# A change to a kernel

A Trainium2 kernel in raw Bass. Each change is traced through the code before it is run; then its result is given, and at the end why.

## The inputs

The reference program's inputs, by name, type and shape:

~~~text
L0_attn_a_hidden_states: float32 [8, 1024, 256]
L0_attn_a_mu_x: float32 [256]
L0_attn_a_W_x1: float32 [160, 256]
L0_attn_a_W_x2: float32 [256, 160]
L0_attn_a_x_bias: float32 [5, 256]
L0_attn_a_W_r: float32 [128, 256]
L0_attn_a_W_k: float32 [128, 256]
L0_attn_a_W_v: float32 [256, 256]
L0_attn_a_W_g: float32 [256, 256]
L0_attn_a_A_w: float32 [64, 256]
L0_attn_a_B_w: float32 [128, 64]
L0_attn_a_b_w: float32 [128]
L0_attn_a_bonus: float32 [4, 32]
L0_attn_a_gn_weight: float32 [256]
L0_attn_a_gn_bias: float32 [256]
L0_attn_a_W_o: float32 [256, 256]
L0_attn_b_Wqkv: float32 [256, 768]
L0_attn_b_bqkv: float32 [768]
L0_attn_b_Wout: float32 [256, 256]
L0_attn_b_bout: float32 [256]
L0_ffn_fast_b: float32 [16, 16]
L0_ffn_w_fc: float32 [1024, 256]
L0_ffn_w_proj: float32 [256, 1024]
L0_ffn_u: float32 [1024, 16]
L0_ffn_v: float32 [16, 256]
L0_ffn_gate: float32 []
~~~

## The kernel

This version passes the check below. Parts that the changes do not touch are left out, as marked.

~~~python
import math
from contextlib import ExitStack
import numpy as np
from concourse import mybir
# ... lines 5 to 10 stand in the diff
P = 128
BATCH, SEQ, DIM = 8, 1024, 256
KT = DIM // P
TOKENS = BATCH * SEQ
BANK = 512
CHUNK = BANK
CT = CHUNK // P
CHUNKS = TOKENS // CHUNK
EPS = 1e-5
HEADS_A, KD, VD, LOWRANK, GATERANK, MIXES = 4, 128, 256, 32, 64, 5
HK, HV = KD // HEADS_A, VD // HEADS_A
SUB = 32
# ... lines 23 to 30 stand in the diff
HEADS, HD, GROUP = 16, 16, 4
GROUPS = HEADS // GROUP
# ... lines 33 to 42 left out
    return [(2 * float(m), 2.0 ** (int(e) - 1)) for m, e in zip(mantissa, exponent)]
def constants():
# ... lines 45 to 54 stand in the diff
    i, j = np.arange(QB)[:, None], q[None, :] // P
    sign, near = np.where(i == j, np.where(i < CT, -1, 1), np.sign(i - j)), np.arange(P)
    c["c_qrows"] = np.concatenate([(picked * (q % P))[1:QB - 1], picked])
    c["c_krows"] = np.ones((STACK - SHIFTROW, SEQ))
    c["c_kbias"] = np.concatenate([-power * sign[1:QB - 1], power * (sign * (q % P) - P * np.abs(i - j))], 1)
    short = np.minimum(0, 2 * (near[None, :] - near[:, None]))
# ... lines 61 to 69 left out
class Ring:
    def __init__(self, places, free):
        self.places, self.free, self.taken, self.at = places, [free] * len(places), 0, {}
    def take(self, name, used_up):
        i = self.taken % len(self.places)
        self.taken += 1
        self.at[name] = self.places[i]
        before, self.free[i] = self.free[i], used_up
        return self.places[i], before
# ... lines 79 to 95 left out
def recurrent_mixer(nc, banks, x_in, x_out, d):
    with nc.cleanup_on_exit(), ExitStack() as ctx:
# ... lines 98 to 104 stand in the diff
        w_r, w_k = sb("w_r", [P, KT, KD]), sb("w_k", [P, KT, KD])
        w_v, w_g, w_o = sb("w_v", [P, KT, VD]), sb("w_g", [P, KT, VD]), sb("w_o", [P, KT, DIM])
        w_a, w_b = sb("w_a", [P, KT, GATERANK]), sb("w_b", [GATERANK, KD])
        b_w, bonus = sb("b_w", [P, 1]), sb("bonus", [P, 1])
        gn_w, gn_b = sb("gn_w", [P, KT]), sb("gn_b", [P, KT])
        v_mean, by_head = sb("v_mean", [P, KT * HEADS_A]), sb("by_head", [P, HEADS_A])
# ... lines 111 to 114 left out
        xn_t = [sb(f"xn_t{i}", [P, KT, 1 + CHUNK]) for i in range(2)]
        deltas = [sb(f"delta{i}", [P, KT, CHUNK]) for i in range(2)]
# ... lines 117 to 119 left out
        gate_low = sb("gate_low", [GATERANK, CHUNK])
        decay = [sb(f"decay{i}", [P, 2 * CHUNK]) for i in range(2)]
        q = [sb(f"q{i}", [P, CHUNK]) for i in range(2)]
        k = [sb(f"k{i}", [P, CHUNK]) for i in range(2)]
        q_up = [[q[i]] + [sb(f"q_up{i}_{l}", [P, CHUNK]) for l in range(1, TREE + 1)] for i in range(2)]
        k_up = [[k[i]] + [sb(f"k_up{i}_{l}", [P, CHUNK]) for l in range(1, TREE + 1)] for i in range(2)]
        offset = np.cumsum([0] + [CHUNK >> l for l in range(TREE + 1)]).tolist()
# ... lines 127 to 133 stand in the diff
        spread_state = [sb(f"spread_state{i}", [P, HEADS_A, HV]) for i in range(2)]
        o_bufs = [sb(f"o{i}", [P, CT, VD]) for i in range(2)]
# ... lines 136 to 142 stand in the diff
        summed, headed = sem("summed"), sem("headed")
        stats_made, moments = sem("stats_made"), sem("moments")
        eps_added, norm_scale = sem("eps_added"), sem("norm_scale")
        xn_made = sem("xn_made")
        xn_turned, xt_made = sem("xn_turned"), sem("xt_made")
        carried = sem("carried")
# ... lines 149 to 163 stand in the diff
        o_squared, o_power, o_eps, o_rstd = sem("o_squared"), sem("o_power"), sem("o_eps"), sem("o_rstd")
        o_scaled, o_gated = sem("o_scaled"), sem("o_gated")
        o_turned, o_t_made = sem("o_turned"), sem("o_t_made")
        y_ready, y_added = sem("y_ready"), sem("y_added")
        ORDER = (1, 0, 2, 3, 4)
        MIXED = ((0, 0), (1, 0), (0, 1), (1, 1), (2, 0), (3, 0), (2, 1), (3, 1), (4, 0), (4, 1))
        SCALED = [max(i for i, (j, _) in enumerate(MIXED) if j == mix) + 1 for mix in range(MIXES)]
# ... lines 171 to 179 stand in the diff
            names = " ".join("abc"[:len(ap.shape) - 1])
            pairs = ap.rearrange(f"{names} (n two m) -> {names} n two m", two=2, m=1 << l)
            return pairs[:, :, 1, :] if len(ap.shape) == 2 else pairs[:, :, :, 1, :]
# ... lines 183 to 189 left out
        def tensor(pe):
            def normalize(c):
                xt = xn_t[c % 2]
# ... lines 193 to 199 stand in the diff
                            pe.wait_ge(xn_made, 4 * c + i + 1)
                        turn = pe.transpose(b[:, i * P:(i + 1) * P], xn[i][:, kt * P:(kt + 1) * P], ident[:, :])
                    turn.then_inc(xn_turned, 1)
                    if kt == 0:
                        yield
# ... lines 205 to 211 stand in the diff
                    pe.matmul(b[0:rows, :], w_x1[:, 0, m * P:m * P + rows], mixed_x[:, 0, :], start=True, stop=False)
                    pe.matmul(b[0:rows, :], w_x1[:, 1, m * P:m * P + rows], mixed_x[:, 1, :], start=False, stop=True).then_inc(z_ready, 1)
                    yield
            def prepare(c):
                par = c % 2
                z = zs[par]
                def mix_in(turn):
                    for i in (turn, turn + 1):
                        j, kt = MIXED[i]
# ... lines 221 to 241 stand in the diff
                            pe.matmul(out, mix(j)[:, 0, tok:tok + P], w[:, 0, :], start=True, stop=False)
                            last = pe.matmul(out, mix(j)[:, 1, tok:tok + P], w[:, 1, :], start=False, stop=True)
                        last.then_inc(ready, 1)
                        yield
                pe.wait_ge(z_made, 2 * c + 2)
                for turn in (0, 2, 4, 6):
                    mix_in(turn)
                    yield
# ... lines 250 to 256 stand in the diff
                project(w_r, 1, "r", (q_made, c + 1), r_ready)
                yield
                project(w_k, 2, "k", (k_made, c + 1), k_ready)
# ... lines 260 to 268 stand in the diff
                for _ in range(TREE - 4):
                    yield
            def recur(c):
                par = c % 2
                qs, ks = q_up[par], k_up[par]
                for tree in (tree_dve, tree_pool, tree_act):
                    pe.wait_ge(tree, TREE * (c + 1))
                pe.wait_ge(v_made, 2 * c + 2)
# ... lines 277 to 309 stand in the diff
                        r = h * HK
# ... lines 311 to 317 stand in the diff
                        pe.matmul(b[:, 0:VD], qs[TREE][:, tok:tok + P], spread_state[now][:, :, :].rearrange("p h n -> p (h n)"),
                                  start=True, stop=False)
                    pe.wait_ge(near_placed, t + 1)
                    for h in range(HEADS_A):
                        last = pe.matmul(b[:, h * HV:(h + 1) * HV], weights[:, h, :], v[par][:, i, h * HV:(h + 1) * HV],
# ... lines 323 to 332 left out
            def finish(c):
                o = o_bufs[c % 2]
                for _ in range(4):
# ... lines 336 to 342 stand in the diff
                    turn.then_inc(o_turned, 1)
# ... lines 344 to 350 stand in the diff
                    pe.matmul(b[:, 0:DIM], o_t[:, 1, i * P:(i + 1) * P], w_o[:, 1, :], start=False, stop=True).then_inc(y_ready, 1)
                    yield
            pe.wait_ge(first_in, 16 * FIRSTS)
            pe.wait_ge(zeroed, 1)
# ... lines 355 to 358 left out
        def scalar(act):
            def normalize(c):
                xt, z = xn_t[c % 2], zs[c % 2]
                yield
                yield
# ... lines 364 to 373 stand in the diff
                yield
                for m in range(2):
                    act.wait_ge(z_ready, 2 * c + m + 1)
# ... lines 377 to 383 stand in the diff
                    act.wait_ge(o_ready, CT * (c + 1))
                    act.wait_ge(state_made, CT * (c + 1))
            def prepare(c):
                par = c % 2
                dec = decay[par]
                levels = carry(c)
                for _ in range(4):
                    yield
# ... lines 392 to 414 stand in the diff
                for m in range(KT):
# ... lines 416 to 422 stand in the diff
            def carry(c):
                qs, ks = q_up[c % 2], k_up[c % 2]
                act.wait_ge(k_made, c + 1)
                for l in range(TREE):
                    blocks = lambda ap: ap.rearrange("p (n two m) -> p n two m", two=2, m=1 << l)
                    if l:
                        act.wait_ge(tree_dve, TREE * c + l)
                        act.wait_ge(tree_pool, TREE * c + l)
                        act.wait_ge(tree_act, TREE * c + l)
                    act.activation(blocks(qs[l + 1][:, :])[:, :, 0, :], blocks(qs[l][:, :])[:, :, 0, :], ACT.Copy)
                    act.activation(blocks(ks[l + 1][:, :])[:, :, 1, :], blocks(ks[l][:, :])[:, :, 1, :],
                                   ACT.Copy).then_inc(tree_act, 1)
                    yield
            def recur(c):
                par, o = c % 2, o_bufs[c % 2]
# ... lines 438 to 463 stand in the diff
                    if i + 1 < CT:
# ... lines 465 to 468 left out
            def finish(c):
                o = o_bufs[c % 2]
                act.wait_ge(o_made, CT * (c + 1))
# ... lines 472 to 474 left out
                for _ in range(4):
# ... lines 476 to 482 stand in the diff
            act.wait_ge(first_in, 16 * FIRSTS)
            act.wait_ge(zeroed, 1)
# ... lines 485 to 488 left out
        def vector(dve):
            def normalize(c):
                par, x = c % 2, xs[c % X_BUFS]
                xt, delta = xn_t[par], deltas[par]
# ... lines 493 to 506 left out
                for i in range(CT):
                    dve.tensor_scalar(xn[i][:, :], x[:, i, :], mean_var[:, i, 0:1], norm_rstd[:, i:i + 1],
                                      ALU.subtract, ALU.mult).then_inc(xn_made, 1)
                yield
                yield
                yield
# ... lines 513 to 519 stand in the diff
                    dve.wait_ge(z_ready, 2 * c)
                for kt in range(KT):
                    last = dve.scalar_tensor_tensor(out=mixed_x[:, kt, :], in0=delta[:, kt, :], scalar=mu_x[:, kt:kt + 1],
                                                    in1=xt[:, kt, 1:], op0=ALU.mult, op1=ALU.add)
                last.then_inc(mixed_x_made, 1)
                yield
                yield
# ... lines 527 to 541 stand in the diff
                yield
                for _ in range(2):
                    next(levels)
                    yield
# ... lines 546 to 552 stand in the diff
                yield from levels
            def carry(c):
                qs, tots = q_up[c % 2], totals[c % 2]
                dve.wait_ge(q_made, c + 1)
                dve.wait_ge(decay_made, 2 * c + 2)
                if c >= 2:
                    dve.wait_ge(o_ready, CT * (c - 1))
                    dve.wait_ge(state_made, CT * (c - 1))
                for l in range(TREE):
                    blocks = lambda ap: ap.rearrange("p (n two m) -> p n two m", two=2, m=1 << l)
                    tot = tots[l].rearrange("p (n two) -> p n two", two=2)
                    if l:
                        dve.wait_ge(tree_act, TREE * c + l)
                        dve.wait_ge(tree_dve, TREE * c + l)
                    dve.tensor_tensor(blocks(qs[l + 1][:, :])[:, :, 1, :], blocks(qs[l][:, :])[:, :, 1, :],
                                      spread(tot[:, :, 0], 1 << l), ALU.mult)
                    dve.tensor_tensor(tots[l + 1], tot[:, :, 0], tot[:, :, 1], ALU.mult).then_inc(tree_dve, 1)
                    yield
            def recur(c):
                par = c % 2
# ... lines 573 to 596 stand in the diff
                        dve.wait_ge(state_spread, t)
                    if t % QB == 0:
                        dve.tensor_copy(then[:, :], kv[:, 0:HV]).then_inc(state_made, 1)
                    else:
                        dve.scalar_tensor_tensor(out=then[:, :], in0=now[:, :], scalar=totals[par][TREE][:, i:i + 1],
                                                 in1=kv[:, 0:HV], op0=ALU.mult, op1=ALU.add).then_inc(state_made, 1)
# ... lines 603 to 610 left out
            def finish(c):
# ... lines 612 to 615 left out
                dve.tensor_reduce(rstd[:, :], groups(o_sq), axis=AX.X, op=ALU.add).then_inc(o_power, 1)
# ... lines 617 to 619 left out
                dve.tensor_tensor(groups(o[:, :, :]), groups(o[:, :, :]), spread(rstd[:, :], HV), ALU.mult).then_inc(o_scaled, 1)
                for _ in range(4):
# ... lines 622 to 631 stand in the diff
                dve.wait_ge(summed, 1)
                dve.tensor_scalar(v_mean[:, :], v_mean[:, :], 1.0 / HV, None, ALU.mult).then_inc(summed, 1)
                dve.wait_ge(summed, 2)
                dve.tensor_tensor(heads, heads, spread(v_mean[:, :], HV), ALU.subtract).then_inc(readied, 1)
# ... lines 636 to 641 left out
            dve.wait_ge(zeroed, 1)
# ... lines 643 to 646 left out
        def gpsimd(pool):
            def normalize(c):
                xt = xn_t[c % 2]
# ... lines 650 to 652 left out
                pool.tensor_scalar(norm_rstd[:, :], mean_var[:, :, 1], EPS, None, ALU.add).then_inc(eps_added, 1)
                pool.wait_ge(eps_added, c + 1)
                pool.tensor_tensor(norm_rstd[:, :], norm_rstd[:, :], minus_half[:, :], ALU.pow).then_inc(norm_scale, 1)
                yield
# ... lines 657 to 663 stand in the diff
                    pool.wait_ge(xt_made, 2 * c)
                    pool.tensor_copy(xt[:, :, 0:1], xn_t[1 - c % 2][:, :, CHUNK:CHUNK + 1]).then_inc(carried, 1)
                for _ in range(4):
# ... lines 667 to 676 stand in the diff
            def carry(c):
                qs, ks, tots = q_up[c % 2], k_up[c % 2], totals[c % 2]
                pool.wait_ge(k_made, c + 1)
                pool.wait_ge(decay_made, 2 * c + 2)
                if c >= 2:
                    pool.wait_ge(o_ready, CT * (c - 1))
                for l in range(TREE):
                    blocks = lambda ap: ap.rearrange("p (n two m) -> p n two m", two=2, m=1 << l)
                    tot = tots[l].rearrange("p (n two) -> p n two", two=2)
                    if l:
                        pool.wait_ge(tree_act, TREE * c + l)
                        pool.wait_ge(tree_dve, TREE * c + l)
                        pool.wait_ge(tree_pool, TREE * c + l)
# ... lines 690 to 692 left out
                    pool.tensor_tensor(blocks(ks[l + 1][:, :])[:, :, 0, :], blocks(ks[l][:, :])[:, :, 0, :],
                                       spread(tot[:, :, 1], 1 << l), ALU.mult).then_inc(tree_pool, 1)
                    yield
            def recur(c):
                yield
                for i in range(CT):
# ... lines 699 to 701 left out
                    pool.wait_ge(state_made, t + 1)
                    if t:
                        pool.wait_ge(o_ready, t)
                    pool.tensor_tensor(spread_state[(t + 1) % 2][:, :, :], state[(t + 1) % 2][:, :].unsqueeze(1).to_broadcast([P, HEADS_A, HV]),
                                       spread(by_head[:, :], HV), ALU.mult).then_inc(state_spread, 1)
                    yield
            def finish(c):
                yield
                pool.wait_ge(o_power, c + 1)
                pool.tensor_scalar(rstd[:, :], rstd[:, :], 1.0 / HV, EPS, ALU.mult, ALU.add).then_inc(o_eps, 1)
# ... lines 712 to 715 left out
                pool.wait_ge(o_t_made, 2 * c + 2)
                pool.wait_ge(gated, 2 * c + 2)
                pool.tensor_tensor(o_t[:, :, :], o_t[:, :, :], gate[c % 3][:, :, :], ALU.mult).then_inc(o_gated, 1)
# ... lines 719 to 723 left out
            pool.memset(half[:, :], -0.5).then_inc(zeroed, 1)
            pool.wait_ge(zeroed, 1)
# ... lines 726 to 729 left out
        def sync(sp):
# ... lines 731 to 736 left out
            def store(c):
                sp.wait_ge(y_added, CT * (c + 1))
# ... lines 739 to 741 left out
            sp.dma_start(ident[:, :], d["c_ident"]).then_inc(first_in, 16)
            sp.dma_start(mu_x[:, :], d["mu_x"]).then_inc(first_in, 16)
            again = slice((MIXES - 1) * LOWRANK, MIXES * LOWRANK)
            sp.dma_start(w_x1[:, :, 0:MIXES * LOWRANK], tiled(d["W_x1"])).then_inc(first_in, 16)
            sp.dma_start(w_x1[:, :, MIXES * LOWRANK:], tiled(d["W_x1"][:, again])).then_inc(first_in, 16)
# ... lines 747 to 749 left out
            sp.dma_start(w_x2[LOWRANK:2 * LOWRANK, MIXES - 1, :], d["W_x2"][again, :]).then_inc(weights_in, 16)
            sp.dma_start(x_bias[:, :, :], d["x_bias"]).then_inc(weights_in, 16)
# ... lines 752 to 754 left out
            sp.dma_start(b_w[:, :], column(d["b_w"])).then_inc(weights_in, 16)
            sp.dma_start(bonus[:, :], column(d["bonus"].rearrange("h k -> (h k)"))).then_inc(weights_in, 16)
            sp.dma_start(mask[:, :], d["c_mask"]).then_inc(weights_in, 16)
# ... lines 758 to 773 left out
def feed_forward(nc, banks, x_in, x_out, d, tag, prepared):
    with nc.cleanup_on_exit(), ExitStack() as ctx:
        sb = lambda n, s, dt=F32: ctx.enter_context(nc.sbuf_tensor(f"{tag}_{n}", s, dt))
        sem = lambda n: nc.alloc_semaphore(f"{tag}_{n}")
        COPIES = 3
        ROWS = COPIES * SUB
        X_BUFS = 5
        first_use = not prepared
        ident = sb("ident", [P, P])
# ... lines 783 to 788 left out
        if first_use:
            fc, proj = sb("fc", [P, HT, DIM]), sb("proj", [P, KT, HIDDEN])
            u, v, fast_b = sb("u", [P, HT, RANK]), sb("v", [RANK, DIM]), sb("fast_b", [RANK, RANK])
            gate, gate_fc = sb("gate", [P, 1]), sb("gate_fc", [P, HT])
            scale_proj = sb("scale_proj", [P, KT])
            upper, lower = sb("upper", [P, HT]), sb("lower", [P, HT])
# ... lines 795 to 814 left out
        low_ready, low_hi_made, low_made = sem("low_ready"), sem("low_hi_made"), sem("low_made")
        h_ready, relu_made, square_made = sem("h_ready"), sem("relu_made"), sem("square_made")
        r_hi_made, r_lo_made = sem("r_hi_made"), sem("r_lo_made")
        y_ready, y_scaled, y_added = sem("y_ready"), sem("y_scaled"), sem("y_added")
# ... lines 819 to 825 left out
        normal, high, back = ([banks[:, i, :] for i in r] for r in (range(2), range(2, 5), range(5, 8)))
# ... lines 827 to 836 left out
        def tensor(pe):
# ... lines 838 to 897 left out
            def up(c):
                x_hi, x_lo, low = x_hi_bufs[c % 2], x_lo_bufs[c % 2], low_bufs[c % 2]
# ... lines 900 to 910 left out
            def down(c):
                par = c % 2
# ... lines 913 to 932 left out
        def scalar(act):
# ... lines 934 to 944 left out
            def normalize(c):
                x_hi, low = x_hi_bufs[c % 2], low_bufs[c % 2]
# ... lines 947 to 981 left out
        def vector(dve):
# ... lines 983 to 1037 left out
            def normalize(c):
                x, x_hi, x_lo, low = xs[c % X_BUFS], x_hi_bufs[c % 2], x_lo_bufs[c % 2], low_bufs[c % 2]
# ... lines 1040 to 1070 left out
            def up(c):
                par = c % 2
# ... lines 1073 to 1181 left out
def attention(nc, banks, x_in, x_out, d):
    with nc.cleanup_on_exit(), ExitStack() as ctx:
        sb = lambda n, s, dt=F32: ctx.enter_context(nc.sbuf_tensor("b_" + n, s, dt))
        sem = lambda n: nc.alloc_semaphore("b_" + n)
        GW = GROUP * HD
        VW = HD + 1
        SLOT = P // GROUP
        SETS, X_BUFS = 3, 2
        ALL = BATCH * GROUPS
        PAIRS = GROUP // ROWGROUPS
        PARTS = P // STACK
        WIDTH = BANK // 2
        ident, halves = sb("ident", [P, P]), sb("halves", [P, PARTS, P], BF16)
# ... lines 1195 to 1242 left out
        y_ready, y_made, y_added, y_biased = sem("y_ready"), sem("y_made"), sem("y_added"), sem("y_biased")
# ... lines 1244 to 1301 left out
        def tensor(pe):
# ... lines 1303 to 1321 left out
            def make_values(b):
                xn_t = xn_ts[b % 2]
# ... lines 1324 to 1330 left out
            def make_stacks(g):
                b, hg = divmod(g, GROUPS)
                xn_t = xn_ts[b % 2]
# ... lines 1334 to 1365 left out
            def weigh(t, use, kb, part):
# ... lines 1367 to 1371 left out
                for i in range(GROUP):
                    last = pe.matmul(values[i * SLOT:i * SLOT + VW, cols], v[:, kb, hg * GROUP + i, :],
                                     p_t[(2 * t + i % 2) % P_BUFS][:, i // 2, cols], start=kb == 0 and part == 0, stop=kb == QB - 1 and part == 1,
                                     tile_position=(0, i * SLOT))
# ... lines 1376 to 1430 left out
            m, _ = misc.take(("bias",), (bias_made, 1))
# ... lines 1432 to 1436 left out
        def scalar(act):
            def normalize(b):
                xn_t = xn_ts[b % 2]
# ... lines 1440 to 1457 left out
            def make_stacks(g):
                hg = g % GROUPS
                for half in range(HALVES):
# ... lines 1461 to 1467 left out
                    act.activation(qk_hi[:, cols], m, ACT.Identity, bias=b_scaled[:, hg:hg + 1],
                                   scale=scale_qk[:, 0:1]).then_inc(qk_hi_made, 1)
                    act.activation(qk[:, cols], m, ACT.Identity, bias=b_scaled[:, hg:hg + 1],
                                   scale=scale_qk[:, 0:1]).then_inc(qk_made, 1)
# ... lines 1472 to 1600 left out
            dve.tensor_tensor(b_out[:, :], b_out[:, :], misc.at["bias",][:, 0:DIM], ALU.add).then_inc(bias_made, 1)
# ... lines 1602 to 1765 left out
def build(nc, d, out):
    with ExitStack() as ctx:
        banks = ctx.enter_context(nc.psum_tensor("banks", [P, 8, BANK], F32))
# ... lines 1769 to 1800 left out
~~~

## The check

Each version is built for the chip and then run in the instruction-level simulator with its race detector on. The run must end, and the outputs must be finite and agree with the reference within bounds. A version can fail by a data race, a semaphore race, a deadlock, NaN or inf, wrong values, a read of memory that it has not written, or a refusal by the build. The simulator fills memory that was never written with NaN and refuses most reads of bytes that still belong to an earlier tile.

## Change 1, to the kernel above

~~~diff
--- before.py
+++ after.py
@@ -5,6 +5,7 @@
 F32 = mybir.dt.float32
 BF16 = mybir.dt.bfloat16
 F32R = mybir.dt.float32r
+I32 = mybir.dt.int32
 ALU = mybir.AluOpType
 ACT = mybir.ActivationFunctionType
 AX = mybir.AxisListType
@@ -23,8 +24,7 @@
 BLOCK = 64
 NEARBY = 6
 LEVEL = [0] + [BLOCK + l * BLOCK // 2 for l in range(NEARBY)]
-MASKED = LEVEL[NEARBY - 1]
-LEVELS_ADDED = NEARBY - 2
+LEVELS_ADDED = NEARBY - 1
 TREE = 7
 HIDDEN, RANK = 1024, 16
 HT = HIDDEN // P
@@ -45,10 +45,9 @@
     c = {"c_ident": np.eye(P, dtype=np.float32)}
     s, t = np.arange(P)[:, None] % BLOCK, np.arange(BLOCK)[None, :]
     parts = [(s == t) | (s // 2 == t // 2) & (s % 2 == 0) & (t % 2 == 1)]
-    for level in range(1, NEARBY - 1):
+    for level in range(1, NEARBY):
         m = 1 << level
         parts.append(((s // (2 * m) == t // (2 * m)) & (s // m % 2 == 0))[:, t[0] // m % 2 == 1])
-    parts.append(s < BLOCK // 2)
     c["c_mask"] = np.concatenate(parts, 1).astype(np.float32)
     q, power = np.arange(SEQ), np.asarray([power for _, power in slopes()])[:, None, None]
     picked = (q[None, :] // P == np.arange(QB)[:, None]).astype(np.float32)
@@ -98,7 +97,8 @@
         sb = lambda n, s, dt=F32: ctx.enter_context(nc.sbuf_tensor("a_" + n, s, dt))
         sem = lambda n: nc.alloc_semaphore("a_" + n)
         X_BUFS = 5
-        ident, mask = sb("ident", [P, P]), sb("mask", [P, MASKED + 1])
+        ident, mask = sb("ident", [P, P]), sb("mask", [P, LEVEL[NEARBY]])
+        mask_bits = sb("mask_bits", [P, LEVEL[NEARBY]], I32)
         mu_x, x_bias = sb("mu_x", [P, KT]), sb("x_bias", [P, MIXES, KT])
         w_x1 = sb("w_x1", [P, KT, (MIXES + 1) * LOWRANK])
         w_x2 = sb("w_x2", [P, MIXES, DIM])
@@ -127,7 +127,7 @@
         totals = [[decay[i][:, offset[l]:offset[l + 1]] for l in range(TREE + 1)] for i in range(2)]
         v = [sb(f"v{i}", [P, CT, VD]) for i in range(2)]
         gate = [sb(f"gate{i}", [P, KT, CHUNK]) for i in range(3)]
-        masked = [sb(f"masked{i}", [P, HEADS_A, MASKED]) for i in range(2)]
+        masked = [sb(f"masked{i}", [P, HEADS_A, BLOCK]) for i in range(2)]
         pair = [sb(f"pair{i}", [P, HEADS_A, P]) for i in range(2)]
         k_tok = [sb(f"k_tok{i}", [P, P]) for i in range(2)]
         state = [sb(f"state{i}", [P, HV]) for i in range(2)]
@@ -136,7 +136,7 @@
         o_t = sb("o_t", [P, KT, CHUNK])
         o_sq = o_t[:, :, :].rearrange("p k (a n) -> p (k a) n", n=VD)
         rstd, half = sb("rstd", [P, CT * HEADS_A]), sb("half", [P, CT * HEADS_A])
-        products = banks[:, 4:8, :]
+        products = banks[:, 6:8, :].rearrange("p b (h n) -> p (b h) n", h=HEADS_A // 2)
         first_in, weights_in = sem("first_in"), sem("weights_in")
         x_in_sem, x_out_sem = [sem(f"x_in{i}") for i in range(X_BUFS)], [sem(f"x_out{i}") for i in range(X_BUFS)]
         zeroed, readied = sem("zeroed"), sem("readied")
@@ -149,15 +149,15 @@
         delta_made, mixed_x_made = sem("delta_made"), sem("mixed_x_made")
         z_ready, z_made = sem("z_ready"), sem("z_made")
         mu_ready, mu_scaled = sem("mu_ready"), sem("mu_scaled")
-        mix_made = sem("mix_made")
+        first_mixes, last_mixes = sem("first_mixes"), sem("last_mixes")
         low_ready, low_made, w_ready = sem("low_ready"), sem("low_made"), sem("w_ready")
         decay_made = sem("decay_made")
         r_ready, k_ready, q_made, k_made = sem("r_ready"), sem("k_ready"), sem("q_made"), sem("k_made")
         v_ready, v_made = sem("v_ready"), sem("v_made")
         g_ready, g_tanh, gated = sem("g_ready"), sem("g_tanh"), sem("gated")
         tree_dve, tree_pool, tree_act = sem("tree_dve"), sem("tree_pool"), sem("tree_act")
-        multiplied, k_turned = sem("multiplied"), sem("k_turned")
-        masked_made, halves_added, far_placed, k_tok_made = sem("masked_made"), sem("halves_added"), sem("far_placed"), sem("k_tok_made")
+        half_multiplied, multiplied, k_turned = sem("half_multiplied"), sem("multiplied"), sem("k_turned")
+        masked_made, far_placed, k_tok_made = sem("masked_made"), sem("far_placed"), sem("k_tok_made")
         levels_added, near_placed = sem("levels_added"), sem("near_placed")
         state_spread = sem("state_spread")
         kv_ready, state_made, o_ready, o_made = sem("kv_ready"), sem("state_made"), sem("o_ready"), sem("o_made")
@@ -171,9 +171,10 @@
         FIRSTS, WEIGHTS = 4, 6 + 1 + 6 + 4 + 2 * KT
         NORMALIZE, PREPARE, RECUR, FINISH = 7, 14, 8, 12
         Z_ROWS = (P, 2 * LOWRANK)
-        front = Ring([banks[:, 0, :], banks[:, 1, :]], (zeroed, 1))
-        back = Ring([banks[:, 2, :], banks[:, 3, :]], (zeroed, 1))
+        ring = Ring([banks[:, i, :] for i in range(6)], (zeroed, 1))
         mix = lambda j: mixes[j % (MIXES - 1)]
+        def mixed(c, j):
+            return (first_mixes, 2 * c + j + 1) if j < 2 else (last_mixes, 3 * c + j - 1)
         def mix_free(c, j):
             return ((g_ready, 2 * c), (r_ready, c), (k_ready, c), (v_ready, 2 * c), (low_ready, c + 1))[j]
         def upper(ap, l):
@@ -193,7 +194,7 @@
                 yield
                 yield
                 for kt in range(KT):
-                    b, (used, n) = front.take(("xt", c, kt), (xt_made, 2 * c + kt + 1))
+                    b, (used, n) = ring.take(("xt", c, kt), (xt_made, 2 * c + kt + 1))
                     pe.wait_ge(used, n)
                     for i in range(CT):
                         if kt == 0:
@@ -205,7 +206,7 @@
                 yield
                 yield
                 for m in range(2):
-                    b, (used, n) = front.take(("z", c, m), (z_made, 2 * c + m + 1))
+                    b, (used, n) = ring.take(("z", c, m), (z_made, 2 * c + m + 1))
                     pe.wait_ge(used, n)
                     pe.wait_ge(mixed_x_made, c + 1)
                     rows = Z_ROWS[m]
@@ -221,21 +222,21 @@
                         n = ORDER[j]
                         rows = slice((n * LOWRANK + (kt * LOWRANK if n == MIXES - 1 else 0)) % P, None)
                         rows = slice(rows.start, rows.start + LOWRANK)
-                        b, (used, value) = front.take(("mu", c, j, kt), (mu_scaled, 10 * c + i + 1))
+                        b, (used, value) = ring.take(("mu", c, j, kt), (mu_scaled, 10 * c + i + 1))
                         pe.wait_ge(used, value)
                         pe.matmul(b, w_x2[rows, n, kt * P:(kt + 1) * P], z[rows, n * LOWRANK // P, :],
                                   start=True, stop=True, tile_position=(rows.start, 0)).then_inc(mu_ready, 1)
                 def project(w, j, name, used_up, ready, rows=P):
-                    b, (used, n) = front.take((name, c), used_up)
+                    b, (used, n) = ring.take((name, c), used_up)
                     pe.wait_ge(used, n)
-                    pe.wait_ge(mix_made, MIXES * c + j + 1)
+                    pe.wait_ge(*mixed(c, j))
                     pe.matmul(b[0:rows, :], w[:, 0, :], mix(j)[:, 0, :], start=True, stop=False)
                     pe.matmul(b[0:rows, :], w[:, 1, :], mix(j)[:, 1, :], start=False, stop=True).then_inc(ready, 1)
                 def token_major(w, j, name, used_by, ready):
                     for h in range(2):
-                        b, (used, n) = front.take((name, c, h), (used_by, 2 * c + h + 1))
+                        b, (used, n) = ring.take((name, c, h), (used_by, 2 * c + h + 1))
                         pe.wait_ge(used, n)
-                        pe.wait_ge(mix_made, MIXES * c + j + 1)
+                        pe.wait_ge(*mixed(c, j))
                         for i in range(2):
                             tok = (2 * h + i) * P
                             out = b[:, i * VD:(i + 1) * VD]
@@ -250,7 +251,7 @@
                 project(w_a, 0, "low", (low_made, c + 1), low_ready, GATERANK)
                 mix_in(8)
                 yield
-                b, (used, n) = front.take(("w", c), (decay_made, 2 * c + 1))
+                b, (used, n) = ring.take(("w", c), (decay_made, 2 * c + 1))
                 pe.wait_ge(used, n)
                 pe.wait_ge(low_made, c + 1)
                 pe.matmul(b, w_b[:, :], gate_low[:, :], start=True, stop=True).then_inc(w_ready, 1)
@@ -260,9 +261,9 @@
                 yield
                 yield from token_major(w_v, 3, "v", v_made, v_ready)
                 for m in range(KT):
-                    b, (used, n) = front.take(("g", c, m), (gated, 2 * c + m + 1))
+                    b, (used, n) = ring.take(("g", c, m), (gated, 2 * c + m + 1))
                     pe.wait_ge(used, n)
-                    pe.wait_ge(mix_made, MIXES * c + 5)
+                    pe.wait_ge(*mixed(c, 4))
                     pe.matmul(b, w_g[:, 0, m * P:(m + 1) * P], mix(4)[:, 0, :], start=True, stop=False)
                     pe.matmul(b, w_g[:, 1, m * P:(m + 1) * P], mix(4)[:, 1, :], start=False, stop=True).then_inc(g_ready, 1)
                     yield
@@ -277,33 +278,37 @@
                 def pair_products(i):
                     tok, t = i * P, CT * c + i
                     if t:
-                        pe.wait_ge(halves_added, t)
+                        pe.wait_ge(levels_added, LEVELS_ADDED * t)
                         pe.wait_ge(far_placed, t)
-                    for l in range(NEARBY):
-                        kk, qq = ks[l], qs[l]
+                    for heads in ((0, 2), (1, 3)):
+                        for l in range(NEARBY):
+                            for at in range(0, P, BLOCK):
+                                now = slice(tok + at, tok + at + BLOCK)
+                                for h in heads:
+                                    r = slice(h * HK, (h + 1) * HK)
+                                    out, moving = products[at:at + BLOCK, h, LEVEL[l]:LEVEL[l + 1]], qs[l][r, now]
+                                    if l:
+                                        out, moving = out.rearrange("p (n m) -> p n m", m=1 << l), upper(moving, l)
+                                    pe.matmul(out, ks[l][r, now], moving, start=True, stop=True, tile_position=(h * HK, at))
                         for at in range(0, P, BLOCK):
-                            now = slice(tok + at, tok + at + BLOCK)
-                            for h in range(HEADS_A):
+                            late = tok + BLOCK + at // 2
+                            for h in heads:
                                 r = slice(h * HK, (h + 1) * HK)
-                                out, moving = products[at:at + BLOCK, h, LEVEL[l]:LEVEL[l + 1]], qq[r, now]
-                                if l:
-                                    out, moving = out.rearrange("p (n m) -> p n m", m=1 << l), upper(moving, l)
-                                pe.matmul(out, kk[r, now], moving, start=True, stop=True, tile_position=(h * HK, at))
-                    for h in range(HEADS_A):
-                        r = slice(h * HK, (h + 1) * HK)
-                        last = pe.matmul(products[0:BLOCK, h, LEVEL[NEARBY]:LEVEL[NEARBY] + BLOCK],
-                                         ks[NEARBY][r, tok:tok + BLOCK], qs[NEARBY][r, tok + BLOCK:tok + P],
-                                         start=True, stop=True, tile_position=(h * HK, 0))
+                                last = pe.matmul(products[at:at + BLOCK, h, LEVEL[NEARBY]:], ks[NEARBY][r, tok:tok + BLOCK],
+                                                 qs[NEARBY][r, late:late + BLOCK // 2], start=True, stop=True, tile_position=(h * HK, at))
+                        if heads[0] == 0:
+                            last.then_inc(half_multiplied, 1)
+                            b, (used, n) = ring.take(("k", c, i), (k_tok_made, t + 1))
+                            pe.wait_ge(used, n)
+                            pe.transpose(b[:, 0:P], ks[TREE][:, tok:tok + P], ident[:, :]).then_inc(k_turned, 1)
+                            pe.wait_ge(half_multiplied, t + 1)
                     last.then_inc(multiplied, 1)
-                    b, (used, n) = back.take(("k", c, i), (k_tok_made, t + 1))
-                    pe.wait_ge(used, n)
-                    pe.transpose(b[:, 0:P], ks[TREE][:, tok:tok + P], ident[:, :]).then_inc(k_turned, 1)
                 def advance(i):
                     tok, t = i * P, CT * c + i
                     fresh = t % QB == 0
                     now = t % 2
                     keys, weights = k_tok[t % 2], pair[t % 2]
-                    b, (used, n) = back.take(("kv", c, i), (state_made, t + 1))
+                    b, (used, n) = ring.take(("kv", c, i), (state_made, t + 1))
                     pe.wait_ge(used, n)
                     pe.wait_ge(k_tok_made, t + 1)
                     for h in range(HEADS_A):
@@ -311,7 +316,7 @@
                         last = pe.matmul(b[r:r + HK, 0:HV], keys[:, r:r + HK], v[par][:, i, h * HV:(h + 1) * HV],
                                          start=True, stop=True, tile_position=(0, r))
                     last.then_inc(kv_ready, 1)
-                    b, (used, n) = back.take(("o", c, i), (o_made, t + 1))
+                    b, (used, n) = ring.take(("o", c, i), (o_made, t + 1))
                     pe.wait_ge(used, n)
                     if not fresh:
                         pe.wait_ge(state_spread, t)
@@ -336,7 +341,7 @@
                     yield
                 pe.wait_ge(o_scaled, c + 1)
                 for kt in range(KT):
-                    b, (used, n) = back.take(("o_t", c, kt), (o_t_made, 2 * c + kt + 1))
+                    b, (used, n) = ring.take(("o_t", c, kt), (o_t_made, 2 * c + kt + 1))
                     pe.wait_ge(used, n)
                     for i in range(CT):
                         turn = pe.transpose(b[:, i * P:(i + 1) * P], o[:, i, kt * P:(kt + 1) * P], ident[:, :])
@@ -344,7 +349,7 @@
                 for _ in range(3):
                     yield
                 for i in range(CT):
-                    b, (used, n) = back.take(("y", c, i), (y_added, 4 * c + i + 1))
+                    b, (used, n) = ring.take(("y", c, i), (y_added, 4 * c + i + 1))
                     pe.wait_ge(used, n)
                     pe.wait_ge(o_gated, c + 1)
                     pe.matmul(b[:, 0:DIM], o_t[:, 0, i * P:(i + 1) * P], w_o[:, 0, :], start=True, stop=False)
@@ -364,10 +369,11 @@
                 for kt in range(KT):
                     act.wait_ge(xn_turned, 2 * c + kt + 1)
                     if c >= 2:
-                        act.wait_ge(mix_made, MIXES * (c - 1))
+                        act.wait_ge(*mixed(c - 2, 1))
+                        act.wait_ge(*mixed(c - 2, 4))
                     if c >= 1:
                         act.wait_ge(carried, c)
-                    act.activation(xt[:, kt, 1:], front.at["xt", c, kt], ACT.Copy).then_inc(xt_made, 1)
+                    act.activation(xt[:, kt, 1:], ring.at["xt", c, kt], ACT.Copy).then_inc(xt_made, 1)
                     if kt == 0:
                         yield
                 yield
@@ -377,7 +383,7 @@
                     if c >= 2:
                         act.wait_ge(mu_ready, 10 * (c - 1))
                     rows = Z_ROWS[m]
-                    act.activation(z[0:rows, m, :], front.at["z", c, m][0:rows, :], ACT.Tanh).then_inc(z_made, 1)
+                    act.activation(z[0:rows, m, :], ring.at["z", c, m][0:rows, :], ACT.Tanh).then_inc(z_made, 1)
                     yield
             def used_up(c):
                 if c >= 0:
@@ -392,23 +398,23 @@
                 act.wait_ge(low_ready, c + 1)
                 if c >= 1:
                     act.wait_ge(w_ready, c)
-                act.activation(gate_low[:, :], front.at["low", c][0:GATERANK, :], ACT.Tanh).then_inc(low_made, 1)
+                act.activation(gate_low[:, :], ring.at["low", c][0:GATERANK, :], ACT.Tanh).then_inc(low_made, 1)
                 yield
                 act.wait_ge(w_ready, c + 1)
                 used_up(c - 2)
-                act.activation(dec[:, 0:CHUNK], front.at["w", c], ACT.Exp, bias=b_w[:, 0:1]).then_inc(decay_made, 1)
+                act.activation(dec[:, 0:CHUNK], ring.at["w", c], ACT.Exp, bias=b_w[:, 0:1]).then_inc(decay_made, 1)
                 act.wait_ge(decay_made, 2 * c + 1)
                 act.activation(dec[:, 0:CHUNK], dec[:, 0:CHUNK], ACT.Exp, scale=-1.0).then_inc(decay_made, 1)
                 act.wait_ge(r_ready, c + 1)
-                act.activation(q[par][:, :], front.at["r", c], ACT.Copy).then_inc(q_made, 1)
+                act.activation(q[par][:, :], ring.at["r", c], ACT.Copy).then_inc(q_made, 1)
                 yield
                 act.wait_ge(k_ready, c + 1)
-                act.activation(k[par][:, :], front.at["k", c], ACT.Copy).then_inc(k_made, 1)
+                act.activation(k[par][:, :], ring.at["k", c], ACT.Copy).then_inc(k_made, 1)
                 yield
                 for h in range(2):
                     two = slice(2 * h, 2 * h + 2)
                     act.wait_ge(v_ready, 2 * c + h + 1)
-                    act.activation(v[par][:, two, :], front.at["v", c, h].rearrange("p (t n) -> p t n", t=2),
+                    act.activation(v[par][:, two, :], ring.at["v", c, h].rearrange("p (t n) -> p t n", t=2),
                                    ACT.Copy).then_inc(v_made, 1)
                     next(levels)
                     yield
@@ -416,7 +422,7 @@
                     act.wait_ge(g_ready, 2 * c + m + 1)
                     if c >= 3:
                         act.wait_ge(o_gated, c - 2)
-                    act.activation(gate[c % 3][:, m, :], front.at["g", c, m], ACT.Tanh, scale=0.5).then_inc(g_tanh, 1)
+                    act.activation(gate[c % 3][:, m, :], ring.at["g", c, m], ACT.Tanh, scale=0.5).then_inc(g_tanh, 1)
                     next(levels)
                     yield
                 yield from levels
@@ -438,26 +444,27 @@
                 def pair_products(i):
                     t = CT * c + i
                     weights, near = pair[t % 2], masked[t % 2]
-                    act.wait_ge(halves_added, t + 1)
+                    act.wait_ge(levels_added, LEVELS_ADDED * (t + 1))
                     if t >= 2:
                         act.wait_ge(o_ready, t - 1)
-                    act.activation(weights[0:BLOCK, :, BLOCK:P], products[0:BLOCK, :, LEVEL[NEARBY]:LEVEL[NEARBY] + BLOCK],
-                                   ACT.Copy).then_inc(far_placed, 1)
+                    for at in range(0, P, BLOCK):
+                        late = BLOCK + at // 2
+                        last = act.activation(weights[0:BLOCK, :, late:late + BLOCK // 2], products[at:at + BLOCK, :, LEVEL[NEARBY]:], ACT.Copy)
+                    last.then_inc(far_placed, 1)
                     act.wait_ge(k_turned, t + 1)
                     if t >= 2:
                         act.wait_ge(kv_ready, t - 1)
-                    act.activation(k_tok[t % 2][:, :], back.at["k", c, i][:, 0:P], ACT.Copy).then_inc(k_tok_made, 1)
-                    act.wait_ge(levels_added, LEVELS_ADDED * (t + 1))
+                    act.activation(k_tok[t % 2][:, :], ring.at["k", c, i][:, 0:P], ACT.Copy).then_inc(k_tok_made, 1)
                     for at in range(0, P, BLOCK):
                         rows = slice(at, at + BLOCK)
-                        last = act.activation(weights[rows, :, rows], near[rows, :, 0:BLOCK], ACT.Copy)
+                        last = act.activation(weights[rows, :, rows], near[rows, :, :], ACT.Copy)
                     last.then_inc(near_placed, 1)
                 def advance(i):
                     t = CT * c + i
                     act.wait_ge(o_ready, t + 1)
                     if c >= 2:
                         act.wait_ge(o_turned, 2 * (c - 1))
-                    act.activation(o[:, i, :], back.at["o", c, i][:, 0:VD], ACT.Copy).then_inc(o_made, 1)
+                    act.activation(o[:, i, :], ring.at["o", c, i][:, 0:VD], ACT.Copy).then_inc(o_made, 1)
                 pair_products(0)
                 yield
                 for i in range(CT):
@@ -476,7 +483,7 @@
                     yield
                 for kt in range(KT):
                     act.wait_ge(o_turned, 2 * c + kt + 1)
-                    act.activation(o_t[:, kt, :], back.at["o_t", c, kt], ACT.Identity, scale=gn_w[:, kt:kt + 1],
+                    act.activation(o_t[:, kt, :], ring.at["o_t", c, kt], ACT.Identity, scale=gn_w[:, kt:kt + 1],
                                    bias=gn_b[:, kt:kt + 1]).then_inc(o_t_made, 1)
                 for _ in range(FINISH - 4):
                     yield
@@ -513,7 +520,8 @@
                 dve.wait_ge(xt_made, 2 * c + 2)
                 dve.wait_ge(carried, c + 1)
                 if c >= 2:
-                    dve.wait_ge(mix_made, MIXES * (c - 1))
+                    dve.wait_ge(*mixed(c - 2, 1))
+                    dve.wait_ge(*mixed(c - 2, 4))
                 dve.tensor_tensor(delta[:, :, :], xt[:, :, 0:CHUNK], xt[:, :, 1:], ALU.subtract).then_inc(delta_made, 1)
                 dve.wait_ge(delta_made, c + 1)
                 if c:
@@ -527,15 +535,19 @@
                 yield
             def prepare(c):
                 par = c % 2
-                delta = deltas[par]
+                xt, delta = xn_t[par], deltas[par]
                 levels = carry(c)
                 for i, (j, kt) in enumerate(MIXED):
                     n, (used, value) = ORDER[j], mix_free(c, j)
                     if kt == 0 and value:
                         dve.wait_ge(used, value)
                     dve.wait_ge(mu_ready, 10 * c + i + 1)
-                    dve.scalar_tensor_tensor(out=mix(j)[:, kt, :], in0=front.at["mu", c, j, kt], scalar=x_bias[:, n, kt:kt + 1],
+                    dve.scalar_tensor_tensor(out=mix(j)[:, kt, :], in0=ring.at["mu", c, j, kt], scalar=x_bias[:, n, kt:kt + 1],
                                              in1=delta[:, kt, :], op0=ALU.add, op1=ALU.mult).then_inc(mu_scaled, 1)
+                    if i == 3:
+                        for own in range(2):
+                            dve.wait_ge(mu_scaled, 10 * c + SCALED[own])
+                            dve.tensor_tensor(mix(own)[:, :, :], mix(own)[:, :, :], xt[:, :, 1:], ALU.add).then_inc(first_mixes, 1)
                     if i % 2:
                         yield
                 yield
@@ -546,7 +558,7 @@
                 for m in range(KT):
                     out = gate[c % 3][:, m, :]
                     dve.wait_ge(g_tanh, 2 * c + m + 1)
-                    dve.scalar_tensor_tensor(out=out, in0=out, scalar=1.0, in1=front.at["g", c, m],
+                    dve.scalar_tensor_tensor(out=out, in0=out, scalar=1.0, in1=ring.at["g", c, m],
                                              op0=ALU.add, op1=ALU.mult).then_inc(gated, 1)
                     next(levels)
                     yield
@@ -573,24 +585,22 @@
                 def pair_products(i):
                     t = CT * c + i
                     near = masked[t % 2]
-                    sums = near[:, :, 0:BLOCK]
-                    level = lambda ap, l: ap[:, :, LEVEL[l]:LEVEL[l + 1]].rearrange("p h (n m) -> p h n m", m=1 << l)
+                    level = lambda ap, l: ap[:, LEVEL[l]:LEVEL[l + 1]].rearrange("p (n m) -> p n m", m=1 << l)
                     dve.wait_ge(multiplied, t + 1)
                     if t >= 2:
                         dve.wait_ge(near_placed, t - 1)
-                    dve.tensor_tensor(near[:, :, :], products[:, :, 0:MASKED],
-                                      mask[:, 0:MASKED].unsqueeze(1).to_broadcast([P, HEADS_A, MASKED]), ALU.mult).then_inc(masked_made, 1)
+                    dve.tensor_tensor(near[:, :, :], products[:, :, 0:BLOCK],
+                                      mask[:, 0:BLOCK].unsqueeze(1).to_broadcast([P, HEADS_A, BLOCK]), ALU.mult).then_inc(masked_made, 1)
                     dve.wait_ge(masked_made, t + 1)
-                    dve.scalar_tensor_tensor(out=upper(sums, NEARBY - 1), in0=level(products, NEARBY - 1), scalar=mask[:, MASKED:MASKED + 1],
-                                             in1=upper(sums, NEARBY - 1), op0=ALU.mult, op1=ALU.add).then_inc(halves_added, 1)
-                    dve.wait_ge(halves_added, t + 1)
-                    for l in range(1, NEARBY - 1):
+                    for l in range(1, NEARBY):
+                        picked = level(mask_bits, l).unsqueeze(1).to_broadcast([P, HEADS_A, BLOCK >> (l + 1), 1 << l])
+                        moved = products[:, :, LEVEL[l]:LEVEL[l + 1]].rearrange("p h (n m) -> p h n m", m=1 << l)
                         if l > 1:
                             dve.wait_ge(levels_added, LEVELS_ADDED * t + l - 1)
-                        dve.tensor_tensor(upper(sums, l), upper(sums, l), level(near, l), ALU.add).then_inc(levels_added, 1)
+                        dve.copy_predicated(upper(near[:, :, :], l), picked, moved).then_inc(levels_added, 1)
                 def advance(i):
                     t = CT * c + i
-                    now, then, kv = state[t % 2], state[(t + 1) % 2], back.at["kv", c, i]
+                    now, then, kv = state[t % 2], state[(t + 1) % 2], ring.at["kv", c, i]
                     dve.wait_ge(kv_ready, t + 1)
                     if t:
                         dve.wait_ge(state_made, t)
@@ -622,10 +632,11 @@
                     yield
                 for i in range(CT):
                     dve.wait_ge(y_ready, CT * c + i + 1)
-                    dve.tensor_tensor(x[:, i, :], x[:, i, :], back.at["y", c, i][:, 0:DIM], ALU.add).then_inc(y_added, 1)
+                    dve.tensor_tensor(x[:, i, :], x[:, i, :], ring.at["y", c, i][:, 0:DIM], ALU.add).then_inc(y_added, 1)
                     yield
             def get_ready():
                 heads = w_v[:, :, :].rearrange("p k (h n) -> p (k h) n", n=HV)
+                dve.tensor_copy(mask_bits[:, :], mask[:, :])
                 dve.tensor_reduce(v_mean[:, :], heads, axis=AX.X, op=ALU.add).then_inc(summed, 1)
                 dve.tensor_scalar(gn_w[:, :], gn_w[:, :], 0.5, None, ALU.mult)
                 dve.tensor_scalar(gn_b[:, :], gn_b[:, :], 0.5, None, ALU.mult)
@@ -657,7 +668,8 @@
                 yield
                 yield
                 if c >= 2:
-                    pool.wait_ge(mix_made, MIXES * (c - 1))
+                    pool.wait_ge(*mixed(c - 2, 1))
+                    pool.wait_ge(*mixed(c - 2, 4))
                 if c % (SEQ // CHUNK) == 0:
                     pool.memset(xt[:, :, 0:1], 0.0).then_inc(carried, 1)
                 else:
@@ -667,10 +679,11 @@
                     yield
             def prepare(c):
                 xt, levels = xn_t[c % 2], carry(c)
-                yield
-                for j in range(MIXES):
+                for _ in range(3):
+                    yield
+                for j in range(2, MIXES):
                     pool.wait_ge(mu_scaled, 10 * c + SCALED[j])
-                    pool.tensor_tensor(mix(j)[:, :, :], mix(j)[:, :, :], xt[:, :, 1:], ALU.add).then_inc(mix_made, 1)
+                    pool.tensor_tensor(mix(j)[:, :, :], mix(j)[:, :, :], xt[:, :, 1:], ALU.add).then_inc(last_mixes, 1)
                     yield
                 yield
                 yield from levels
~~~

### Trace

1. Hunks in order.
- `I32` added; `MASKED` removed; `LEVELS_ADDED` 4 to 5; `LEVEL` = [0, 64, 96, 128, 160, 192, 224].
- `c_mask` gains a full level 5 part; width 224.
- `mask` [P, 224], new `mask_bits` I32; `masked` [P, 4, 64].
- `products` moves from banks 4-7 to banks 6-7, shape [P, 4, 256].
- `mix_made` splits into `first_mixes` and `last_mixes`; `half_multiplied` added, `halves_added` removed.
- `front` and `back` merge into `ring` over banks 0-5; `mixed(c, j)` added.
- PE: takes renamed; `pair_products` runs heads (0, 2), a transpose, a wait, then heads (1, 3).
- ACT: waits renamed; two far copies; near copy whole.
- DVE: mixes 0 and 1 added here; `copy_predicated` replaces the adds; `get_ready` fills `mask_bits`.
- Pool: mixes 2 to 4 only, three yields first.

2. Do names collide in the merged `ring.at`? `("k", c)` from `project` and `("k", c, i)` from `pair_products` differ in length. `("o", c, i)` and `("o_t", c, kt)` differ in name. Each lookup stays unique.

3. Do two PE row tiles write one bank together? The rearrange gives head h bank 6 + h // 2 and columns 256·(h % 2) onward. Heads 0 and 2 (row tiles 0 and 64) write banks 6 and 7; heads 1 and 3 (rows 32 and 96) also write 6 and 7. The Trainium skill, PSUM — Partial Sum Buffer, states that different row tiles must not access one bank at once and that software must order them. Within a pass each bank sees one row tile. Between passes stands `pe.wait_ge(half_multiplied, t + 1)`, whose increment sits on the last matmul of pass one, and matmuls complete in program order. From pass (1, 3) of t to pass (0, 2) of t+1, `pe.wait_ge(levels_added, 5 * (t + 1))` follows DVE's `wait_ge(multiplied, ...)`. Both joints are ordered.

4. Does `start=True` harm a neighbour head? It clears the bank's written-bits, not data. Every product matmul has `start=True, stop=True`, so nothing accumulates and head 0's values survive head 1's writes.

5. Shapes and coverage of `products`. Level 0: 64 columns. Level l: out [64, 32 / 2^l, 2^l], and `upper` of 64 columns gives the same; l = 5 gives [64, 1, 32]. Far part: columns 224:256, 32 wide, moving `late:late + 32`. For at = 0 `late` = tok + 64; for at = 64 it is tok + 96. The stationary operand is [32, 64], giving 64 partitions at column position `at`. All 128 partitions × 256 columns of each head are written before any read.

6. Far copies on ACT. at = 0 copies partitions 0:64 to `weights[0:64, :, 64:96]`. at = 64 copies partitions 64:128 to `weights[0:64, :, 96:128]`. Together they fill columns 64:128 as before, with keys tok..tok+64 on the rows. The second copy reads PSUM from partition 64 and writes SBUF from partition 0. Is that legal on ScalarE? Both starts are multiples of 32 and the counts match; whether the shift is refused, the Trainium skill does not say. This stays open.

7. ACT and DVE on banks 6-7. DVE reads `products` in the masking multiply and in all five `copy_predicated`. ACT waits `levels_added` ≥ 5(t+1) first: 5 at t = 0, 320 at t = 63. So the reads never overlap. PE's rewrite waits for `levels_added` ≥ 5t and `far_placed` ≥ t. The removed later wait on `levels_added` is subsumed by the earlier one, which also guards the read of `near`.

8. Values of `copy_predicated`. Previously each masked level was added into `upper(sums, l)`. A pair (s, t) in a block is selected at one level only: the highest bit where s and t differ, with s lower and t upper. Level 0 covers s = t and bit 0. Supports are disjoint and `near` holds 0 there after the multiply, so a copy equals the add. Level 5: `s // 64 == t // 64` is always true, `s // 32 % 2 == 0` is s < 32, 32 columns, matching the old scalar mask. Width: 64 + 5·32 = 224.

9. Operands of `copy_predicated`. One PSUM input, one SBUF predicate starting at partition 0, shapes [P, 4, 32 >> l, 2^l] on all three: `BLOCK >> (l + 1)` is 16 at l = 1 and 1 at l = 5. The predicate is int32 0 or 1, converted from 0.0 and 1.0. The chain on `near`: `masked_made` ≥ t+1, then `levels_added` ≥ 5t + l − 1 for l = 2..5. The overwrite of `near` waits on `near_placed` ≥ t − 1.

10. Who writes `mask_bits` before the first read? `dve.tensor_copy(mask_bits, mask)` opens `get_ready` and carries no increment. The next instruction increments `summed`, DVE waits `summed` ≥ 1 and ≥ 2, and its queue is strict FIFO, so the wait covers the copy. The load of `mask` increments `weights_in`; `get_ready` already reads `w_v` and `gn_w`. The wait before `get_ready` is in lines left out. `WEIGHTS` is unchanged, with no DMA added.

11. Mix counts. DVE gives 2 `first_mixes` per chunk, so j = 0, 1 finish at 2c+1, 2c+2. Pool gives 3 `last_mixes`: j = 2, 3, 4 at 3c+1..3c+3, equal to 3c + j − 1. `mixed(c - 2, 1)` = 2c − 2 and `mixed(c - 2, 4)` = 3c − 3 are the totals after chunk c − 2. `SCALED` = [3, 4, 7, 8, 10]; at i = 3 DVE has issued 10c+4 increments, so its own waits are met. Each semaphore has a single producer engine.

12. New DVE read of `xt[:, :, 1:]`. DVE's `normalize(c)` waited `xt_made` ≥ 2c+2 earlier. The rewrite in ACT's `normalize(c + 2)` waits both `mixed` values. `mix(4)` reuses buffer 0: `mix_free` waits `low_ready` ≥ c+1, which follows PE's `first_mixes` wait, hence after DVE's add.

13. Can the shared ring deadlock? A take now waits on the consumer of the take six back in PE order, of any stage. That consumer must not depend on PE work after this take. Consumers run in roughly the same yield step as producers, and six back usually reaches an earlier step. Step lengths are constant: DVE yields are untouched and Pool trades two loop yields for two leading ones. ACT's far copy now waits for all five levels, which depend only on `multiplied`, PE work already issued. The tightest spot is `finish`, with two `o_t` takes in one step beside two `mu` takes and up to three recur takes. The interleaving driver is left out, so the cycle can be neither shown nor excluded.

14. Space: `masked` shrinks by 2·4·128·4 = 4096 bytes, `mask_bits` adds 896 and `mask` 124. PSUM uses the same eight banks.

15. Forecast. No printed line gives a certain fault. The riskiest new access is heads 1 and 3 writing banks 6 and 7 after heads 0 and 2, closed by `pe.wait_ge(half_multiplied, t + 1)`. Open risks, in the order they would be met: refusal of the partition-shifted ACT copy or the 4-D `copy_predicated`, then a ring deadlock. A pass is expected.

Verdict before the run: it passes the check (chance of passing: 66 in 100).

### Result

The version passed the check. It also gave the right result on a Trainium2 chip.

## Why change 1 passed

A near version failed with a data race:

~~~text
PsumBankConflict: PSUM bank conflict (core 0): PE WRITE(banks) and the earlier PE WRITE(banks) both use PSUM bank 6, partitions 0-31, and nothing orders them: the earlier instruction is PE instruction #80 and engine PE is only synchronized with PE instructions through #53. PSUM collision: two Tensor Engine matmuls from different row tiles (stationary operands at SBUF partitions 0 and 32, tiling mode 32x64) write the same PSUM bank quadrant (partitions 0-63 and 0-63) without ordering. The PE array runs different row tiles of one tiling mode concurrently; on trn2 this is NRT error 1004 (PSUM_COLLISION) at 4 or more fp32 columns per matmul and silently wrong sums at 1-2 columns.
[cut]
~~~

From that version to this one:

~~~diff
--- before.py
+++ after.py
@@ -157,5 +157,5 @@
         g_ready, g_tanh, gated = sem("g_ready"), sem("g_tanh"), sem("gated")
         tree_dve, tree_pool, tree_act = sem("tree_dve"), sem("tree_pool"), sem("tree_act")
-        multiplied, k_turned = sem("multiplied"), sem("k_turned")
+        half_multiplied, multiplied, k_turned = sem("half_multiplied"), sem("multiplied"), sem("k_turned")
         masked_made, far_placed, k_tok_made = sem("masked_made"), sem("far_placed"), sem("k_tok_made")
         levels_added, near_placed = sem("levels_added"), sem("near_placed")
@@ -298,7 +298,9 @@
                                                  qs[NEARBY][r, late:late + BLOCK // 2], start=True, stop=True, tile_position=(h * HK, at))
                         if heads[0] == 0:
+                            last.then_inc(half_multiplied, 1)
                             b, (used, n) = ring.take(("k", c, i), (k_tok_made, t + 1))
                             pe.wait_ge(used, n)
                             pe.transpose(b[:, 0:P], ks[TREE][:, tok:tok + P], ident[:, :]).then_inc(k_turned, 1)
+                            pe.wait_ge(half_multiplied, t + 1)
                     last.then_inc(multiplied, 1)
                 def advance(i):
~~~

The weak place is the new `products = banks[:, 6:8, :]`. Before the change each head had its own bank among 4 to 7. Now heads 0 and 1 share bank 6, and heads 2 and 3 share bank 7, while `tile_position=(h * HK, at)` puts the heads on row tiles 0, 32, 64 and 96.

The deciding rule comes from the Trainium skill, PSUM — Partial Sum Buffer: different row tiles must not access one bank together, and software must order them. The message states the same rule, with error 1004 at 4 or more columns; these matmuls write 32 or 64.

The loop `for heads in ((0, 2), (1, 3))` gives each bank one row tile per pass. `last.then_inc(half_multiplied, 1)` with `pe.wait_ge(half_multiplied, t + 1)` holds the second pass until the first completes, since matmuls finish in program order. The next t waits on `levels_added`, which follows `multiplied`.

The near version lacks those two lines. Its message names bank 6, stationary partitions 0 and 32, output partitions 0-63: heads 0 and 1 at `at` = 0. Which levels #80 and its partner belong to is not named. For the race detector, the transpose and `pe.wait_ge(used, n)` between the passes did not order the pair.

The trace in hindsight. Step 3 decided it, naming the bank sharing and `pe.wait_ge(half_multiplied, t + 1)`.

Step 13 is false in "depend only on `multiplied`": for t ≥ 2 DVE also passes `dve.wait_ge(near_placed, t - 1)`, an increment ACT issued for t − 2, so no cycle follows.

The result settles the open doubts: the build accepted ACT's copy from partition 64 to partition 0 (step 6) and the 4-D `copy_predicated` with `mask_bits` (step 9), the chip run gave right values with both, and the six-bank `ring` did not deadlock (step 13).

Step 10 rested on the left-out wait before `get_ready`; step 13's take counts per step rested on the left-out driver.

To carry over. When a change packs outputs of row-tiled matmuls into fewer PSUM banks, map each `tile_position` row to its bank and look for a PE wait on a completion semaphore or an explicit drain between any two row tiles of one tiling mode that write one bank and quadrant; program order alone does not separate them.
